# A change to a kernel

A Trainium2 kernel in raw Bass. Each change is traced through the code before it is run; then its result is given, and at the end why.

## The inputs

From the reference program:

~~~python
kernel_name = 'mk_flamingo_gated_d4_seqx_r8_d86fb1'
~~~

The reference program's inputs, by name, type and shape:

~~~text
x: float32 [1, 1024, 128]
ctx_1024: float32 [1, 6404, 128]
mask_Bx1x1xS2_if1: int32 [1, 1, 1, 6404]
mask_Bx1x1xS2_ik0: int32 [1, 1, 1, 6404]
mask_BxS2_bf0: bool [1, 6404]
g_xattn: float32 [4]
g_ffn: float32 [4]
L0_xattn_Wq: float32 [128, 128]
L0_xattn_bq: float32 [128]
L0_xattn_Wk: float32 [128, 128]
L0_xattn_bk: float32 [128]
L0_xattn_Wv: float32 [128, 128]
L0_xattn_bv: float32 [128]
L0_xattn_Wo: float32 [128, 128]
L0_xattn_bo: float32 [128]
L0_ffn_gate_w: float32 [16, 128]
L0_ffn_expert_bias: float32 [16]
L0_ffn_w_gate: float32 [16, 128, 128]
L0_ffn_w_up: float32 [16, 128, 128]
L0_ffn_w_down: float32 [16, 128, 128]
L0_ffn_shared_gate_w: float32 [128, 128]
L0_ffn_shared_up_w: float32 [128, 128]
L0_ffn_shared_down_w: float32 [128, 128]
L1_xattn_wq: float32 [128, 128]
L1_xattn_bq: float32 [128]
L1_xattn_wk: float32 [128, 128]
L1_xattn_bk: float32 [128]
L1_xattn_wv: float32 [128, 128]
L1_xattn_bv: float32 [128]
L1_xattn_wo: float32 [128, 128]
L1_xattn_bo: float32 [128]
L1_ffn_W_in: float32 [128, 512]
L1_ffn_b_in: float32 [512]
L1_ffn_W_out: float32 [512, 128]
L1_ffn_b_out: float32 [128]
L2_xattn_Wq: float32 [128, 128]
L2_xattn_bq: float32 [128]
L2_xattn_Wk: float32 [128, 128]
L2_xattn_bk: float32 [128]
L2_xattn_Wv: float32 [128, 128]
L2_xattn_bv: float32 [128]
L2_xattn_Wo: float32 [128, 128]
L2_xattn_bo: float32 [128]
L2_ffn_Wqkv: float32 [6, 128, 3072]
L2_ffn_q_scale: float32 [6, 64]
L2_ffn_k_scale: float32 [6, 64]
L2_ffn_Wo: float32 [6, 1024, 128]
L2_ffn_ln_g: float32 [6, 128]
L2_ffn_ln_b: float32 [6, 128]
L2_ffn_W1: float32 [6, 128, 682]
L2_ffn_b1: float32 [6, 682]
L2_ffn_W2: float32 [6, 341, 128]
L2_ffn_b2: float32 [6, 128]
L3_xattn_Wq: float32 [128, 128]
L3_xattn_bq: float32 [128]
L3_xattn_Wkv: float32 [128, 256]
L3_xattn_bkv: float32 [256]
L3_xattn_Wout: float32 [128, 128]
L3_xattn_bout: float32 [128]
L3_ffn_router_w: float32 [128, 8]
L3_ffn_w1: float32 [8, 128, 352]
L3_ffn_w3: float32 [8, 128, 352]
L3_ffn_w2: float32 [8, 352, 128]
~~~

## The kernel

This version passes the check below. Parts that the changes do not touch are left out, as marked.

~~~python
from contextlib import ExitStack
import numpy as np
import concourse.bass as bass
from concourse import mybir
ALU = mybir.AluOpType
ACT = mybir.ActivationFunctionType
AX = mybir.AxisListType.X
F32 = mybir.dt.float32
BF16 = mybir.dt.bfloat16
I32 = mybir.dt.int32
ds = bass.ds
P = 128
D = 128
N = 1024
NT = N // P
H = 16
HD = D // H
# ... lines 18 to 32 stand in the diff
NEG1 = -1e30
LOWEST = -3e38
EPS = 1e-5
QC = 512
NQC = N // QC
G = 4
# ... lines 39 to 43 left out
VW = HD + 1
class Memory:
    def __init__(self, nc, ctx, tag):
        self.nc, self.ctx, self.tag, self.sems = nc, ctx, tag, []
        ctx.callback(self.clear)
    def sb(self, name, shape, dt=F32):
        return self.ctx.enter_context(self.nc.sbuf_tensor(f"{self.tag}_{name}", shape, dt))
    def ps(self, name, shape, dt=F32):
        return self.ctx.enter_context(self.nc.psum_tensor(f"{self.tag}_{name}", shape, dt))
    def sem(self, name):
        self.sems.append(self.nc.alloc_semaphore(f"{self.tag}_{name}"))
        return self.sems[-1]
# ... lines 56 to 59 left out
def chain(eng, sem):
    count = [0]
    def link(ins):
        count[0] += 1
        ins.then_inc(sem, 1)
        eng.wait_ge(sem, count[0])
    return link
def settle(eng, sem):
    eng.sem_inc(sem, 1)
# ... lines 69 to 72 left out
        block = ctx.enter_context(nc.Block())
        @block.gpsimd
        def _(pool):
            pool.memset(ident[:, :], 0.0).then_inc(zeroed, 1)
            pool.wait_ge(zeroed, 1)
            pool.affine_select(out=ident[:, :], in_=ident[:, :], compare_op=ALU.not_equal, fill=1.0,
                               base=0, pattern=[[-1, P]], channel_multiplier=1)
# ... lines 80 to 82 left out
        loaded = m.sem("loaded")
        block = ctx.enter_context(nc.Block())
        @block.sync
        def _(sp):
            sp.dma_start(xs[:, :, :], x[0].rearrange("(t p) d -> p t d", p=P)).then_inc(loaded, 16)
            sp.wait_ge(loaded, 16)
def store_rows(nc, xs, out):
    with ExitStack() as ctx:
        m = Memory(nc, ctx, "storex")
        stored = m.sem("stored")
        block = ctx.enter_context(nc.Block())
        @block.sync
# ... lines 95 to 274 stand in the diff
        stats, aggr = m.sb("stats", [P, NT, 6]), m.sb("aggr", [P, NT, 2])
        eps, std, rstd = m.sb("eps", [P, 1]), m.sb("std", [P, NT, 1]), m.sb("rstd", [P, NT, 1])
        xn = m.sb("xn", [P, NT, D])
        tp = m.ps("tp", [P, NT, P])
        step, var_ready, std_ready = m.sem("step"), m.sem("var_ready"), m.sem("std_ready")
        normed, turned = m.sem("normed"), m.sem("turned")
        block = ctx.enter_context(nc.Block())
# ... lines 282 to 297 left out
        def _(act):
            act.wait_ge(var_ready, 1)
            act.activation(std[:, :, :], aggr[:, :, 1:2], ACT.Sqrt, bias=eps[:, 0:1]).then_inc(std_ready, 1)
            for half in range(2):
                act.wait_ge(turned, half + 1)
                act.copy(xT[:, half * 512:(half + 1) * 512],
                         tp[:, half * 4:half * 4 + 4, :].rearrange("p t c -> p (t c)"))
        @block.tensor
        def _(pe):
            for t in range(NT):
                pe.wait_ge(normed, t + 1)
                last = pe.transpose(tp[:, t, :], xn[:, t, :], ident[:, :])
                if t % 4 == 3:
                    last.then_inc(turned, 1)
def queries(nc, xT, wq, bq, scale, qst, tag):
    with ExitStack() as ctx:
# ... lines 314 to 320 stand in the diff
                                             m.sem("ready"), m.sem("stored"))
        aux_ready = m.sem("aux_ready")
        block = ctx.enter_context(nc.Block())
        @block.sync
        def _(sp):
            sp.dma_start(w[:, :], wq).then_inc(loaded, 16)
# ... lines 327 to 336 stand in the diff
            pool.memset(aux[:, :, 1, :], 0.0).then_inc(aux_ready, 1)
        @block.tensor
        def _(pe):
            pe.wait_ge(loaded, 32)
            for half in range(2):
                last = pe.matmul(ps[:, half * 512:(half + 1) * 512], w[:, :], xT[:, half * 512:(half + 1) * 512],
                                 start=True, stop=True)
            last.then_inc(done, 1)
        @block.vector
        def _(dve):
            link = chain(dve, step)
# ... lines 348 to 363 stand in the diff
    W = 192
    NW = KPAD // W
    CT = CH // W
    UNITS = H * NT
    LINKS = 2 * ROUNDS - 1
    SLACK = 5e-7
    FLOOR = 100.0
# ... lines 371 to 377 stand in the diff
        work = m.sb("work", [P, NW, 8])
        best = m.sb("best", [P, 4, TOPK])
        edge = m.sb("edge", [P, 2, UNITS])
        ones, eighth, flag = m.sb("ones", [P, 1]), m.sb("eighth", [P, 1]), m.sb("flag", [P, 2])
# ... lines 382 to 385 left out
        k_loaded = [m.sem(f"k_loaded{i}") for i in range(2)]
        settled, dve_settled = m.sem("settled"), m.sem("dve_settled")
        scored, copied, rows_free = m.sem("scored"), m.sem("copied"), m.sem("rows_free")
        cand_ready, merged, flagged, counted = m.sem("cand_ready"), m.sem("merged"), m.sem("flagged"), m.sem("counted")
        decided, searched, step = m.sem("decided"), m.sem("searched"), m.sem("step")
        eighth_ready = m.sem("eighth_ready")
        block = ctx.enter_context(nc.Block())
# ... lines 393 to 400 stand in the diff
            load(1, 1)
            with sp.Fori(1, H // 2) as hp:
                for par in range(2):
                    sp.wait_ge(scored, hp * (2 * NT * NCH) + (par - 1) * NT * NCH)
                    load(hp * 2 + par, par)
        @block.tensor
        def _(pe):
            def count_flags():
                pe.matmul(flags[:, :], flag[:, 0:1], ones[:, :], start=True, stop=False)
# ... lines 410 to 417 stand in the diff
                            unit = hp * (2 * NT) + t2 * 2 + (par * NT + half)
                            for c in range(NCH):
                                pe.wait_ge(copied, unit * NCH + (c + 1))
                                settle(pe, settled)
# ... lines 422 to 427 left out
                        pe.wait_ge(flagged, hp * (2 * NT) + t2 * 2 + (par * NT + 2))
# ... lines 429 to 526 left out
def set_shift(nc, top, qst, ident, tag):
    with ExitStack() as ctx:
        m = Memory(nc, ctx, tag)
        neg, rest = m.sb("neg", [P, P]), m.sb("rest", [P, P])
        parts = m.sb("parts", [P, 3, P], BF16)
        tp = m.ps("tp", [P, P])
        turned, step, ready, stored = m.sem("turned"), m.sem("step"), m.sem("ready"), m.sem("stored")
        block = ctx.enter_context(nc.Block())
        @block.tensor
        def _(pe):
            pe.transpose(tp[:, :], top[:, :], ident[:, :]).then_inc(turned, 1)
        @block.vector
        def _(dve):
            link = chain(dve, step)
            dve.wait_ge(turned, 1)
            link(dve.tensor_scalar(neg[:, :], tp[:, :], -1.0, None, ALU.mult))
            link(dve.tensor_copy(parts[:, 0, :], neg[:, :]))
            link(dve.tensor_tensor(rest[:, :], neg[:, :], parts[:, 0, :], ALU.subtract))
            link(dve.tensor_copy(parts[:, 1, :], rest[:, :]))
            dve.tensor_tensor(parts[:, 2, :], rest[:, :], parts[:, 1, :], ALU.subtract).then_inc(ready, 1)
        @block.sync
        def _(sp):
            sp.wait_ge(ready, 1)
            for i in range(3):
# ... lines 551 to 557 stand in the diff
    SLOTS = 3
    PROBS = 3
    HEADS_AT = 3
    with ExitStack() as ctx:
        m = Memory(nc, ctx, tag)
        kg = [m.sb(f"kg{i}", [P, 2, KPAD], BF16) for i in range(2)]
# ... lines 564 to 572 left out
        kg_loaded, qb_loaded = ([m.sem(f"{n}_loaded{i}") for i in range(2)] for n in ("kg", "qb"))
# ... lines 574 to 577 left out
        block = ctx.enter_context(nc.Block())
        @block.sync
# ... lines 580 to 588 stand in the diff
                    sp.dma_start(qb[u % 2][64 * (j % 2):64 * (j % 2) + ROWS, j // 2, :],
                                 qst[g * G + j, 0:ROWS, qc * QC:(qc + 1) * QC]).then_inc(qb_loaded[u % 2], 16)
            load_queries(0)
            load_keys(0)
            sp.dma_start(v_all[:, :, :, :], vst_l).then_inc(v_loaded, 16)
# ... lines 594 to 601 left out
        def _(pe):
            def scores(n):
                tile, pair = n // 2, n % 2
# ... lines 605 to 611 stand in the diff
                    rows = slice(64 * half, 64 * half + ROWS)
                    last = pe.matmul(score[n % SLOTS][:, half, :], kg[u // NQC % 2][rows, pair, k * P:(k + 1) * P],
                                     qb[u % 2][rows, pair, :], start=True, stop=True)
# ... lines 615 to 670 left out
        def _(dve):
            def heads(u):
# ... lines 673 to 677 left out
                dve.tensor_tensor(
                    att[:, qc * QT:(qc + 1) * QT, g * (G * HD):(g + 1) * (G * HD)].rearrange("p i (j d) -> p i j d", d=HD),
                    out[:, :, :, 0:HD], rden[:, :, :, :].to_broadcast([P, QT, G, HD]), ALU.mult).then_inc(att_ready, 1)
            dve.memset(lower[:, :], -LOWER).then_inc(cleared, 1)
            dve.memset(zeros[:, :], 0.0).then_inc(cleared, 1)
            for tile in range(TILES):
# ... lines 684 to 688 left out
                                             op1=ALU.mult).then_inc(kept, 1)
# ... lines 690 to 696 stand in the diff
    CW = 494
    NC = -(-S2 // CW)
# ... lines 699 to 703 left out
    with ExitStack() as ctx:
        m = Memory(nc, ctx, tag)
        kg = [m.sb(f"kg{i}", [P, 2, KPAD], BF16) for i in range(2)]
# ... lines 707 to 711 left out
        partial, neg, rest = m.sb("partial", [P, 2, ITEMS, NC]), m.sb("neg", [P, ITEMS]), m.sb("rest", [P, ITEMS])
# ... lines 713 to 717 left out
        row = [m.ps(f"row{i}", [P, QC]) for i in range(3)]
        kg_loaded, qn_loaded = ([m.sem(f"{n}_loaded{i}") for i in range(2)] for n in ("kg", "qn"))
# ... lines 720 to 724 left out
        block = ctx.enter_context(nc.Block())
# ... lines 726 to 737 left out
        @block.sync
# ... lines 739 to 747 stand in the diff
                    sp.dma_start(qn[u % 2][64 * (j % 2):64 * (j % 2) + ROWS, j // 2, :],
                                 qst[g * G + j, 0:ROWS, qc * QC:(qc + 1) * QC]).then_inc(qn_loaded[u % 2], 16)
# ... lines 750 to 752 left out
            sp.dma_start(v_all[:, :, :, :], vst_l).then_inc(v_loaded, 16)
# ... lines 754 to 762 left out
        def _(pe):
            def row_fills(tile, pairs):
                for n in pairs:
# ... lines 766 to 772 stand in the diff
                    for half in range(2):
                        u, item, c = (n + half) // FILLS, (n + half) % FILLS // (2 * NC), (n + half) % (2 * NC) // 2
                        pair, i = item // QT, item % QT
                        rows = slice(64 * half, 64 * half + ROWS)
# ... lines 777 to 926 left out
        w, bias, gt = m.sb("w", [P, D]), m.sb("bias", [P, D]), m.sb("gt", [P, 1])
# ... lines 928 to 932 left out
        loaded, gate_ready, turned, aT_ready, done, step = (
            m.sem("loaded"), m.sem("gate_ready"), m.sem("turned"), m.sem("aT_ready"), m.sem("done"), m.sem("step"))
        block = ctx.enter_context(nc.Block())
        @block.sync
        def _(sp):
            sp.dma_start(w[:, :], wo).then_inc(loaded, 16)
            sp.dma_start(bias[:, :], bo.partition_broadcast(P)).then_inc(loaded, 16)
            sp.dma_start(gt[:, :], gate.partition_broadcast(P)).then_inc(loaded, 16)
# ... lines 941 to 954 left out
        def _(act):
            act.wait_ge(loaded, 48)
            act.activation(th[:, :], gt[:, :], ACT.Tanh).then_inc(gate_ready, 1)
            for half in range(2):
                act.wait_ge(turned, half + 1)
                act.copy(aT[:, half * 4:half * 4 + 4, :], tp[:, half * 4:half * 4 + 4, :]).then_inc(aT_ready, 1)
# ... lines 961 to 971 left out
def route_sigmoid(nc, xT, gate_w, bias, ident, comb, tag):
    E, ROUTE_SCALE = L0_E, 2.826
# ... lines 974 to 983 left out
        loaded, logits_done, scores_ready, step, ready, turned, out_ready, stored = (
            m.sem("loaded"), m.sem("logits_done"), m.sem("scores_ready"), m.sem("step"), m.sem("ready"),
            m.sem("turned"), m.sem("out_ready"), m.sem("stored"))
        block = ctx.enter_context(nc.Block())
        @block.sync
        def _(sp):
            sp.dma_start(w[:, :], gate_w).then_inc(loaded, 16)
            sp.dma_start(b[:, :], bias.partition_broadcast(P)).then_inc(loaded, 16)
            sp.wait_ge(out_ready, 2)
            sp.dma_start(comb[0:E, :], combT[:, :]).then_inc(stored, 16)
            sp.dma_start(comb[E:E + 1, :], one[:, :]).then_inc(stored, 16)
            sp.wait_ge(stored, 32)
# ... lines 996 to 1006 left out
        def _(act):
            act.wait_ge(logits_done, 1)
            act.activation(score[:, :, :], logit[:, :, :], ACT.Sigmoid).then_inc(scores_ready, 1)
            act.wait_ge(turned, 1)
            act.copy(combT[:, :], tp[:, :]).then_inc(out_ready, 1)
# ... lines 1012 to 1031 left out
def route_top2(nc, xT, router_w, ident, comb, tag):
    E, DUMMY = L3_E, -3e38
# ... lines 1034 to 1041 left out
        ps, tp = m.ps("ps", [P, NT, E]), m.ps("tp", [E, N])
        loaded, logits_done, step, diff_ready, ex_ready, ready, turned, out_ready, stored = (
            m.sem("loaded"), m.sem("logits_done"), m.sem("step"), m.sem("diff_ready"), m.sem("ex_ready"),
            m.sem("ready"), m.sem("turned"), m.sem("out_ready"), m.sem("stored"))
        block = ctx.enter_context(nc.Block())
        @block.sync
        def _(sp):
            sp.dma_start(w[:, :], router_w).then_inc(loaded, 16)
            sp.wait_ge(out_ready, 1)
            sp.dma_start(comb[0:E, :], combT[:, :]).then_inc(stored, 16)
            sp.wait_ge(stored, 16)
# ... lines 1053 to 1063 left out
        def _(act):
            act.wait_ge(diff_ready, 1)
            act.activation(ex[:, :, :], diff[:, :, :], ACT.Exp).then_inc(ex_ready, 1)
            act.wait_ge(turned, 1)
            act.copy(combT[:, :], tp[:, :]).then_inc(out_ready, 1)
# ... lines 1069 to 1091 left out
def experts(nc, xT, comb, w_gate, w_up, w_down, E, C, yT, tag):
    S = 2 * C
    HALF = N // 2
# ... lines 1095 to 1107 left out
        loaded = [m.sem(f"loaded{i}") for i in range(2)]
# ... lines 1109 to 1112 left out
        block = ctx.enter_context(nc.Block())
# ... lines 1114 to 1190 left out
        loaded, gate_ready, turned = m.sem("loaded"), m.sem("gate_ready"), m.sem("turned")
        block = ctx.enter_context(nc.Block())
        @block.sync
        def _(sp):
            sp.dma_start(gt[:, :], gate.partition_broadcast(P)).then_inc(loaded, 16)
        @block.scalar
        def _(act):
            act.wait_ge(loaded, 16)
            act.activation(th[:, :], gt[:, :], ACT.Tanh).then_inc(gate_ready, 1)
        @block.tensor
        def _(pe):
            for t in range(NT):
                last = pe.transpose(tp[:, t, :], yT[:, t * P:(t + 1) * P], ident[:, :])
                if t % 4 == 3:
                    last.then_inc(turned, 1)
        @block.vector
        def _(dve):
            dve.wait_ge(gate_ready, 1)
            for t in range(NT):
                if t % 4 == 0:
                    dve.wait_ge(turned, t // 4 + 1)
                dve.scalar_tensor_tensor(out=xs[:, t, :], in0=tp[:, t, :], scalar=th[:, 0:1], in1=xs[:, t, :],
                                         op0=ALU.mult, op1=ALU.add)
ROUND = 12582912.0
def quantized_ffn(nc, xT, w_inT, b_in, w_out, b_out, ident, yT, tag):
    F = 512
    C, HALF = F // P, N // 2
# ... lines 1218 to 1224 left out
        ones = m.sb("ones", [1, P])
        xmax, row, xstep, xmul, xall = (m.sb("xmax", [P, 1]), m.sb("row", [1, 1]), m.sb("xstep", [P, 2]),
                                        m.sb("xmul", [P, 2]), m.sb("xall", [P, 1]))
# ... lines 1228 to 1234 left out
        hp = m.ps("hp", [P, 2, HALF])
        yp = m.ps("yp", [P, 2, HALF])
        loaded, step, asked, given, hid_ready, hp_ready, y_ready, ready = (
            m.sem("loaded"), m.sem("step"), m.sem("asked"), m.sem("given"), m.sem("hid_ready"),
            m.sem("hp_ready"), m.sem("y_ready"), m.sem("ready"))
        block = ctx.enter_context(nc.Block())
        @block.sync
        def _(sp):
            sp.dma_start(wi[:, :, :], w_inT.rearrange("(c p) d -> p c d", p=P)).then_inc(loaded, 16)
            sp.dma_start(wo[:, :, :], w_out.rearrange("(c p) d -> p c d", p=P)).then_inc(loaded, 16)
            sp.dma_start(bi[:, :], b_in).then_inc(loaded, 16)
            sp.dma_start(bo[:, :], b_out.unsqueeze(1)).then_inc(loaded, 16)
# ... lines 1247 to 1326 left out
        def _(act):
            act.wait_ge(loaded, 64)
            for c in range(C):
                for half in range(2):
                    act.wait_ge(hp_ready, 2 * c + half + 1)
                    act.activation(hid[:, c, half * HALF:(half + 1) * HALF], hp[:, half, :], ACT.Gelu,
                                   bias=bi[:, c:c + 1], scale=fs[:, c:c + 1]).then_inc(hid_ready, 1)
DEPTH = 6
LH, LD = 16, 64
PAIRS = LH // 2
WIN = 32
TQ = P - WIN
# ... lines 1339 to 1342 left out
def local_transformer(nc, zT, a, ident):
    HALF = N // 2
# ... lines 1345 to 1347 left out
    with ExitStack() as ctx:
# ... lines 1349 to 1359 left out
        wv, wo = m.sb("wv", [P, LH * LD]), m.sb("wo", [P, PAIRS, D])
# ... lines 1361 to 1383 left out
        block = ctx.enter_context(nc.Block())
# ... lines 1385 to 1650 left out
        def _(dve):
# ... lines 1652 to 1707 left out
            for layer in range(DEPTH):
# ... lines 1709 to 1760 left out
                for half in range(2):
                    cols = slice(half * HALF, (half + 1) * HALF)
                    dve.scalar_tensor_tensor(out=zT[:, cols], in0=bank[6 + half], scalar=bias2[:, layer:layer + 1],
                                             in1=zT[:, cols], op0=ALU.add, op1=ALU.add).then_inc(S["z_ready"], 1)
def rotary_tables():
# ... lines 1766 to 1771 left out
    power = (t - f(N // 2)) / f(WIN // 2)
    scale = base[None, :] ** power[:, None]
    freqs, scale = (np.concatenate([v, v], -1).T.astype(f) for v in (freqs, scale))
    sign = np.where(np.arange(LD) < LD // 2, -1.0, 1.0).astype(f)[:, None]
# ... lines 1776 to 1782 stand in the diff
    comb = nc.dram_tensor("comb", (L0_E + 1, N), F32, kind="Internal").ap()
    score_scale = [1.0 / np.sqrt(D)] + 3 * [1.0 / np.sqrt(HD)]
    with ExitStack() as ctx:
        m = Memory(nc, ctx, "g")
        ident, xs, xT = m.sb("ident", [P, P]), m.sb("xs", [P, NT, D]), m.sb("xT", [P, N])
        def attention(l):
            with ExitStack() as stage:
                s = Memory(nc, stage, f"x{l}")
                top, att = s.sb("top", [P, H * NT]), s.sb("att", [P, NT, D])
# ... lines 1792 to 1802 stand in the diff
                s = Memory(nc, stage, f"y{l}")
                norm_transpose(nc, xs, ident, xT, f"nf{l}")
                y = xT if l == 2 else s.sb("yT", [P, N])
# ... lines 1806 to 1814 left out
                    experts(nc, xT, comb, a["f3_wg"], a["f3_wu"], a["f3_wd"], L3_E, L3_C, y, "e3")
# ... lines 1816 to 1825 stand in the diff
        store_rows(nc, xs, out)
def host_layout(i):
    pad = KPAD - S2
# ... lines 1829 to 1832 left out
    m3 = np.pad(np.asarray(i["mask_BxS2_bf0"]).reshape(-1), (0, pad), constant_values=True).astype(np.int32)
    a["mask3"] = m3
    a["mask3t"] = f(m3.reshape(KT, P).T)
    valid = (np.arange(KPAD) < S2).astype(np.float32)
# ... lines 1837 to 1889 left out
~~~

## The check

Each version is built for the chip and then run in the instruction-level simulator with its race detector on. The run must end, and the outputs must be finite and agree with the reference within bounds. A version can fail by a data race, a semaphore race, a deadlock, NaN or inf, wrong values, a read of memory that it has not written, or a refusal by the build. The simulator fills memory that was never written with NaN and refuses most reads of bytes that still belong to an earlier tile.

## Change 1, to the kernel above

~~~diff
--- before.py
+++ after.py
@@ -18,15 +18,11 @@
 S2 = 6404
 KT = -(-S2 // P)
 KPAD = KT * P
-TB = 3
-NB = KT // TB
-BK = TB * P
-assert NB * TB == KT
 LAYERS = 4
-K_PARTS = (0, 1, 2, 0, 1, 0)
-Q_PARTS = (0, 0, 0, 1, 1, 2)
-NPROD = len(K_PARTS)
-AUX = NPROD * HD
+PARTS = 3
+KROWS = PARTS * HD
+PRODUCTS = ((0, 3), (1, 2), (2, 1))
+AUX = sum(n for _, n in PRODUCTS) * HD
 ROWS = AUX + 6
 HROWS = 64
 NEG0 = -1e20
@@ -95,180 +91,173 @@
         def _(sp):
             sp.dma_start(out[0].rearrange("(t p) d -> p t d", p=P), xs[:, :, :]).then_inc(stored, 16)
             sp.wait_ge(stored, 16)
-def mask_rows(nc, mask0, mask1, mask3, padneg, kmask, kst):
+def load_key_rows(sp, dst, kst_h, kmask_l, sem):
+    row = 0
+    for _, n in PRODUCTS:
+        sp.dma_start(dst[row:row + n * HD, :].rearrange("(d s) c -> d s c", s=n),
+                     kst_h.rearrange("(d s) c -> d s c", s=PARTS)[:, 0:n, :]).then_inc(sem, 16)
+        row += n * HD
+    sp.dma_start(dst[AUX:ROWS, :], kmask_l).then_inc(sem, 16)
+KEY_LOADS = 16 * (len(PRODUCTS) + 1)
+def context_keys_values(nc, a, kmask, kst, vst):
+    CB = 4 * P
+    NCB = -(-KPAD // CB)
     with ExitStack() as ctx:
-        m = Memory(nc, ctx, "mask")
-        m0, m1 = m.sb("m0", [KT, P], I32), m.sb("m1", [KT, P], I32)
-        m3 = m.sb("m3", [KT, P], I32)
+        m = Memory(nc, ctx, "kv")
+        m0, m1, mk3 = (m.sb(n, [KT, P], I32) for n in ("m0", "m1", "mk3"))
         add = m.sb("add", [KT, LAYERS, P])
-        mid, low = m.sb("mid", [KT, LAYERS, P]), m.sb("low", [KT, LAYERS, P])
-        rows = m.sb("rows", [KT, LAYERS, 6, P], BF16)
-        loaded, step, rows_ready = m.sem("loaded"), m.sem("step"), m.sem("rows_ready")
-        rows_stored, copied = m.sem("rows_stored"), m.sem("copied")
+        amid, alow = m.sb("amid", [KT, LAYERS, P]), m.sb("alow", [KT, LAYERS, P])
+        arows = m.sb("arows", [KT, LAYERS, 6, P], BF16)
+        c_all = m.sb("c_all", [P, KPAD])
+        wk_sb, wv_sb = m.sb("wk", [P, LAYERS, D]), m.sb("wv", [P, LAYERS, D])
+        bk_sb, bv_sb = m.sb("bk", [P, LAYERS]), m.sb("bv", [P, LAYERS, D])
+        valid, valid3, m3, keep3 = (m.sb("valid", [P, KT]), m.sb("valid3", [P, KT]),
+                                    m.sb("m3", [P, KT], I32), m.sb("keep3", [P, KT]))
+        kf, rest = [m.sb(f"kf{i}", [P, LAYERS, CB]) for i in range(2)], m.sb("rest", [P, LAYERS, CB])
+        parts = [m.sb(f"parts{i}", [P, LAYERS, PARTS, CB], BF16) for i in range(2)]
+        va = [m.sb(f"va{i}", [P, 4, LAYERS, H, VW]) for i in range(2)]
+        kps = [m.ps(f"kps{i}", [P, CB]) for i in range(LAYERS)]
+        vps = [m.ps(f"vps{i}", [P, LAYERS, D]) for i in range(4)]
+        masks_loaded, weights_loaded, valid_loaded = (m.sem("masks_loaded"), m.sem("weights_loaded"),
+                                                      m.sem("valid_loaded"))
+        ctx_loaded = [m.sem(f"ctx_loaded{i}") for i in range(NCB)]
+        step, rows_ready, rows_stored, keep_ready, valid_ready = (
+            m.sem("step"), m.sem("rows_ready"), m.sem("rows_stored"), m.sem("keep_ready"), m.sem("valid_ready"))
+        keys_done, keys_out, values_done, values_out = (m.sem("keys_done"), m.sem("keys_out"), m.sem("values_done"),
+                                                        m.sem("values_out"))
+        rest_ready, mid_ready, low_ready, ones_ready = (m.sem("rest_ready"), m.sem("mid_ready"), m.sem("low_ready"),
+                                                        m.sem("ones_ready"))
+        keys_stored, values_stored = ([m.sem(f"{n}_stored{i}") for i in range(2)] for n in ("keys", "values"))
         block = ctx.enter_context(nc.Block())
+        def width(b):
+            return min(CB, KPAD - b * CB)
+        def tiles(b):
+            return width(b) // P
         @block.sync
         def _(sp):
-            sp.dma_start(m0[:, :], mask0.rearrange("(t p) -> t p", p=P)).then_inc(loaded, 16)
-            sp.dma_start(m1[:, :], mask1.rearrange("(t p) -> t p", p=P)).then_inc(loaded, 16)
-            sp.dma_start(m3[:, :], mask3.rearrange("(t p) -> t p", p=P)).then_inc(loaded, 16)
-            sp.dma_start(add[:, 2, :], padneg.rearrange("(t p) -> t p", p=P)).then_inc(loaded, 16)
+            for layer in range(LAYERS):
+                sp.dma_start(wk_sb[:, layer, :], a[f"wk{layer}"]).then_inc(weights_loaded, 16)
+            for b in range(2):
+                cols = slice(b * CB, b * CB + width(b))
+                sp.dma_start(c_all[:, cols], a["ctxT"][:, cols]).then_inc(ctx_loaded[b], 16)
+            for layer in range(LAYERS):
+                sp.dma_start(bk_sb[:, layer:layer + 1], a[f"bk{layer}"].unsqueeze(1)).then_inc(weights_loaded, 16)
+                sp.dma_start(wv_sb[:, layer, :], a[f"wv{layer}"]).then_inc(weights_loaded, 16)
+                sp.dma_start(bv_sb[:, layer, :], a[f"bv{layer}"].partition_broadcast(P)).then_inc(weights_loaded, 16)
+            sp.dma_start(valid[:, :], a["valid"]).then_inc(valid_loaded, 16)
+            sp.dma_start(m3[:, :], a["mask3t"]).then_inc(valid_loaded, 16)
+            sp.dma_start(m0[:, :], a["mask0"].rearrange("(t p) -> t p", p=P)).then_inc(masks_loaded, 16)
+            sp.dma_start(m1[:, :], a["mask1"].rearrange("(t p) -> t p", p=P)).then_inc(masks_loaded, 16)
+            sp.dma_start(mk3[:, :], a["mask3"].rearrange("(t p) -> t p", p=P)).then_inc(masks_loaded, 16)
+            sp.dma_start(add[:, 2, :], a["padneg"].rearrange("(t p) -> t p", p=P)).then_inc(masks_loaded, 16)
+            for b in range(2, NCB):
+                cols = slice(b * CB, b * CB + width(b))
+                sp.dma_start(c_all[:, cols], a["ctxT"][:, cols]).then_inc(ctx_loaded[b], 16)
+            for b in range(NCB):
+                par, n = b % 2, width(b)
+                sp.wait_ge(low_ready, b + 1)
+                for layer in range(LAYERS):
+                    sp.dma_start(kst[layer, :, :, b * CB:b * CB + n].rearrange("h (d s) c -> (h d) s c", s=PARTS),
+                                 parts[par][:, layer, :, 0:n]).then_inc(keys_stored[par], 16)
+                sp.wait_ge(values_out, b * 4 + tiles(b))
+                sp.wait_ge(ones_ready, b + 1)
+                for layer in range(LAYERS):
+                    sp.dma_start(vst[layer, :, b * 4:b * 4 + tiles(b), :, :],
+                                 va[par][:, 0:tiles(b), layer, :, :]).then_inc(values_stored[par], 16)
             sp.wait_ge(rows_ready, 1)
             for layer in range(LAYERS):
                 sp.dma_start(kmask[layer].rearrange("r (t c) -> t r c", c=P),
-                             rows[:, layer, :, :]).then_inc(rows_stored, 16)
+                             arows[:, layer, :, :]).then_inc(rows_stored, 16)
             sp.wait_ge(rows_stored, 16 * LAYERS)
-            for layer in range(LAYERS):
-                for i in range(6):
-                    sp.dma_start(kst[layer, :, :, AUX + i, :], kmask[layer, i].rearrange(
-                        "(b c) -> b c", c=BK).unsqueeze(1).to_broadcast([NB, H, BK])).then_inc(copied, 16)
-            sp.wait_ge(copied, 16 * 6 * LAYERS)
+            for par in range(2):
+                sp.wait_ge(keys_stored[par], 16 * LAYERS * ((NCB + 1 - par) // 2))
+                sp.wait_ge(values_stored[par], 16 * LAYERS * ((NCB + 1 - par) // 2))
+        @block.tensor
+        def _(pe):
+            pe.wait_ge(weights_loaded, 16 * 4 * LAYERS)
+            for b in range(NCB):
+                n = width(b)
+                pe.wait_ge(ctx_loaded[b], 16)
+                for layer in range(LAYERS):
+                    if b:
+                        pe.wait_ge(keys_out, (b - 1) * LAYERS + layer + 1)
+                    pe.matmul(kps[layer][:, 0:n], wk_sb[:, layer, :], c_all[:, b * CB:b * CB + n], start=True,
+                              stop=True).then_inc(keys_done, 1)
+                for t in range(tiles(b)):
+                    if b:
+                        pe.wait_ge(values_out, (b - 1) * 4 + t + 1)
+                    pe.matmul(vps[t][:, :, :].rearrange("p l d -> p (l d)"),
+                              c_all[:, b * CB + t * P:b * CB + (t + 1) * P],
+                              wv_sb[:, :, :].rearrange("p l d -> p (l d)"), start=True,
+                              stop=True).then_inc(values_done, 1)
+        @block.scalar
+        def _(act):
+            act.wait_ge(weights_loaded, 16 * 4 * LAYERS)
+            for b in range(NCB):
+                par, n = b % 2, width(b)
+                if b >= 2:
+                    act.wait_ge(rest_ready, b - 1)
+                    act.wait_ge(low_ready, b - 1)
+                    act.wait_ge(keys_stored[par], 16 * LAYERS * (b // 2))
+                for layer in range(LAYERS):
+                    act.wait_ge(keys_done, b * LAYERS + layer + 1)
+                    act.activation(kf[par][:, layer, 0:n], kps[layer][:, 0:n], ACT.Identity,
+                                   bias=bk_sb[:, layer:layer + 1])
+                    act.activation(parts[par][:, layer, 0, 0:n], kps[layer][:, 0:n], ACT.Identity,
+                                   bias=bk_sb[:, layer:layer + 1]).then_inc(keys_out, 1)
+        @block.gpsimd
+        def _(pool):
+            pool.wait_ge(valid_ready, 1)
+            for b in range(NCB):
+                par, n = b % 2, width(b)
+                if b >= 2:
+                    pool.wait_ge(values_stored[par], 16 * LAYERS * (b // 2))
+                for layers, flag in ((slice(0, 3), valid), (slice(3, 4), valid3)):
+                    count = (layers.stop - layers.start) * H
+                    last = pool.tensor_copy(
+                        va[par][:, 0:tiles(b), layers, :, HD].rearrange("p t l h -> p t (l h)"),
+                        flag[:, b * 4:b * 4 + tiles(b)].unsqueeze(2).to_broadcast([P, tiles(b), count]))
+                last.then_inc(ones_ready, 1)
+                pool.wait_ge(rest_ready, b + 1)
+                pool.tensor_copy(parts[par][:, :, 1, 0:n], rest[:, :, 0:n]).then_inc(mid_ready, 1)
         @block.vector
         def _(dve):
-            link = chain(dve, step)
-            link(dve.memset(rows[:, :, :, :], 1.0))
-            dve.wait_ge(loaded, 64)
-            link(dve.tensor_scalar(add[:, 0, :], m0[:, :], 0.0, NEG0, ALU.is_equal, ALU.mult))
-            link(dve.tensor_scalar(add[:, 1, :], m1[:, :], NEG1, None, ALU.mult))
-            link(dve.tensor_scalar(add[:, 3, :], m3[:, :], NEG1, None, ALU.mult))
-            link(dve.tensor_copy(rows[:, :, 0, :], add[:, :, :]))
-            link(dve.tensor_tensor(mid[:, :, :], add[:, :, :], rows[:, :, 0, :], ALU.subtract))
-            link(dve.tensor_copy(rows[:, :, 2, :], mid[:, :, :]))
-            link(dve.tensor_tensor(low[:, :, :], mid[:, :, :], rows[:, :, 2, :], ALU.subtract))
-            dve.tensor_copy(rows[:, :, 4, :], low[:, :, :]).then_inc(rows_ready, 1)
-def context_keys_values(nc, ctxT, wk, bk, wv, bv, valid, mask3t, kst, vst):
-    with ExitStack() as ctx:
-        m = Memory(nc, ctx, "kv")
-        c_all = m.sb("c_all", [P, KPAD])
-        cur = [m.sb(f"cur{i}", [P, BK]) for i in range(2)]
-        wk_sb, wv_sb = m.sb("wk", [P, LAYERS, D]), m.sb("wv", [P, LAYERS * D])
-        bk_sb, bv_sb = m.sb("bk", [P, LAYERS]), m.sb("bv", [P, LAYERS * D])
-        valid_sb, valid3, m3, keep3 = (m.sb("valid", [P, KT]), m.sb("valid3", [P, KT]),
-                                       m.sb("m3", [P, KT], I32), m.sb("keep3", [P, KT]))
-        ones = m.sb("ones", [P, TB, H])
-        kf, rest = [m.sb(f"kf{i}", [P, LAYERS, BK]) for i in range(2)], m.sb("rest", [P, LAYERS, BK])
-        parts = [m.sb(f"parts{i}", [P, LAYERS, NPROD, BK], BF16) for i in range(2)]
-        va = [m.sb(f"va{i}", [P, LAYERS, TB, H, VW]) for i in range(2)]
-        kps, vps = m.ps("kps", [P, LAYERS, 512]), m.ps("vps", [P, TB, 512])
-        loaded, setup, pool_settled = m.sem("loaded"), m.sem("setup"), m.sem("pool_settled")
-        cur_ready, keys_done, values_done = m.sem("cur_ready"), m.sem("keys_done"), m.sem("values_done")
-        keys_out, rest_ready, mid_ready, low_ready = (m.sem("keys_out"), m.sem("rest_ready"),
-                                                      m.sem("mid_ready"), m.sem("low_ready"))
-        va_ready = m.sem("va_ready")
-        keys_stored, values_stored = ([m.sem(f"{n}_stored{i}") for i in range(2)] for n in ("keys", "values"))
-        parts_free, va_free = m.sem("parts_free"), m.sem("va_free")
-        KEY_STORES = 16 * LAYERS
-        VALUE_STORES = 16 * LAYERS
-        LOADS = 16 * (4 * LAYERS + 3)
-        block = ctx.enter_context(nc.Block())
-        def blocks(eng, one_block):
-            with eng.Fori(0, NB // 2) as i:
-                for par in range(2):
-                    one_block(i * 2 + par, i, par)
-            one_block(NB - 1, NB // 2, 0)
-        @block.sync
-        def _(sp):
-            sp.dma_start(c_all[:, :], ctxT).then_inc(loaded, 16)
-            for layer in range(LAYERS):
-                sp.dma_start(wk_sb[:, layer, :], wk[layer]).then_inc(loaded, 16)
-                sp.dma_start(wv_sb[:, layer * D:(layer + 1) * D], wv[layer]).then_inc(loaded, 16)
-                sp.dma_start(bk_sb[:, layer:layer + 1], bk[layer].unsqueeze(1)).then_inc(loaded, 16)
-                sp.dma_start(bv_sb[:, layer * D:(layer + 1) * D],
-                             bv[layer].partition_broadcast(P)).then_inc(loaded, 16)
-            sp.dma_start(valid_sb[:, :], valid).then_inc(loaded, 16)
-            sp.dma_start(m3[:, :], mask3t).then_inc(loaded, 16)
-            sp.sem_inc(parts_free, 1)
-            sp.sem_inc(va_free, 1)
-            sp.sem_inc(keys_stored[1], KEY_STORES)
-            sp.sem_inc(values_stored[1], VALUE_STORES)
-            def one_block(b, i, par):
-                sp.wait_ge(low_ready, b + 1)
-                for layer in range(LAYERS):
-                    dst = kst[layer, ds(b, 1), :, 0:AUX, :].rearrange("o h (d s) c -> (o h) d (s c)", s=NPROD)
-                    sp.dma_start(dst, parts[par][:, layer, :, :].rearrange("p s c -> p (s c)")).then_inc(
-                        keys_stored[par], 16)
-                sp.wait_ge(va_ready, b + 2)
-                for layer in range(LAYERS):
-                    dst = vst[layer, :, ds(b * TB, TB), :, :].rearrange("p t h w -> p (t h w)")
-                    sp.dma_start(dst, va[par][:, layer, :, :, :].rearrange("p t h w -> p (t h w)")).then_inc(
-                        values_stored[par], 16)
-                sp.wait_ge(keys_stored[1 - par], KEY_STORES * (i + 1))
-                sp.sem_inc(parts_free, 1)
-                sp.wait_ge(values_stored[1 - par], VALUE_STORES * (i + 1))
-                sp.sem_inc(va_free, 1)
-            blocks(sp, one_block)
-            sp.wait_ge(keys_stored[0], KEY_STORES * (NB // 2 + 1))
-            sp.wait_ge(values_stored[0], VALUE_STORES * (NB // 2 + 1))
-        @block.tensor
-        def _(pe):
-            pe.wait_ge(loaded, LOADS)
-            pe.sem_inc(va_ready, 1)
-            def one_block(b, i, par):
-                pe.wait_ge(cur_ready, b + 1)
-                pe.wait_ge(keys_out, b + 1)
-                for layer in range(LAYERS):
-                    last = pe.matmul(kps[:, layer, 0:BK], wk_sb[:, layer, :], cur[par][:, :], start=True, stop=True)
-                last.then_inc(keys_done, 1)
-                pe.wait_ge(va_ready, b + 1)
-                for t in range(TB):
-                    last = pe.matmul(vps[:, t, :], cur[par][:, t * P:(t + 1) * P], wv_sb[:, :], start=True, stop=True)
-                last.then_inc(values_done, 1)
-            blocks(pe, one_block)
-        @block.scalar
-        def _(act):
-            act.wait_ge(loaded, LOADS)
-            act.sem_inc(keys_out, 1)
-            def one_block(b, i, par):
-                act.wait_ge(keys_done, b + 1)
-                act.wait_ge(parts_free, b + 1)
-                for layer in range(LAYERS):
-                    act.activation(kf[par][:, layer, :], kps[:, layer, 0:BK], ACT.Identity,
-                                   bias=bk_sb[:, layer:layer + 1])
-                    last = act.activation(parts[par][:, layer, 0, :], kps[:, layer, 0:BK], ACT.Identity,
-                                          bias=bk_sb[:, layer:layer + 1])
-                last.then_inc(keys_out, 1)
-            blocks(act, one_block)
-        @block.gpsimd
-        def _(pool):
-            def one_block(b, i, par):
-                pool.wait_ge(rest_ready, b + 1)
-                settle(pool, pool_settled)
-                pool.tensor_copy(parts[par][:, :, 1, :], rest[:, :, :]).then_inc(mid_ready, 1)
-            blocks(pool, one_block)
-        @block.vector
-        def _(dve):
-            link = chain(dve, setup)
-            dve.wait_ge(loaded, LOADS)
-            link(dve.tensor_scalar(keep3[:, :], m3[:, :], 0.0, None, ALU.is_equal))
-            link(dve.tensor_tensor(valid3[:, :], keep3[:, :], valid_sb[:, :], ALU.mult))
-            link(dve.memset(ones[:, :, :], 1.0))
-            dve.tensor_copy(cur[0][:, :], c_all[:, 0:BK]).then_inc(cur_ready, 1)
-            def one_block(b, i, par):
-                if not isinstance(b, int):
-                    dve.tensor_copy(cur[1 - par][:, :], c_all[:, ds(b * BK + BK, BK)]).then_inc(cur_ready, 1)
-                dve.wait_ge(keys_out, b + 2)
-                dve.tensor_tensor(rest[:, :, :], kf[par][:, :, :], parts[par][:, :, 0, :],
+            def masks():
+                link = chain(dve, step)
+                link(dve.memset(arows[:, :, :, :], 1.0))
+                dve.wait_ge(masks_loaded, 64)
+                link(dve.tensor_scalar(add[:, 0, :], m0[:, :], 0.0, NEG0, ALU.is_equal, ALU.mult))
+                link(dve.tensor_scalar(add[:, 1, :], m1[:, :], NEG1, None, ALU.mult))
+                link(dve.tensor_scalar(add[:, 3, :], mk3[:, :], NEG1, None, ALU.mult))
+                link(dve.tensor_copy(arows[:, :, 0, :], add[:, :, :]))
+                link(dve.tensor_tensor(amid[:, :, :], add[:, :, :], arows[:, :, 0, :], ALU.subtract))
+                link(dve.tensor_copy(arows[:, :, 2, :], amid[:, :, :]))
+                link(dve.tensor_tensor(alow[:, :, :], amid[:, :, :], arows[:, :, 2, :], ALU.subtract))
+                dve.tensor_copy(arows[:, :, 4, :], alow[:, :, :]).then_inc(rows_ready, 1)
+            dve.wait_ge(valid_loaded, 32)
+            dve.tensor_scalar(keep3[:, :], m3[:, :], 0.0, None, ALU.is_equal).then_inc(keep_ready, 1)
+            dve.wait_ge(keep_ready, 1)
+            dve.tensor_tensor(valid3[:, :], keep3[:, :], valid[:, :], ALU.mult).then_inc(valid_ready, 1)
+            dve.wait_ge(weights_loaded, 16 * 4 * LAYERS)
+            for b in range(NCB):
+                par, n = b % 2, width(b)
+                dve.wait_ge(keys_out, (b + 1) * LAYERS)
+                dve.tensor_tensor(rest[:, :, 0:n], kf[par][:, :, 0:n], parts[par][:, :, 0, 0:n],
                                   ALU.subtract).then_inc(rest_ready, 1)
-                dve.tensor_copy(parts[par][:, :, 3, :], parts[par][:, :, 0, :])
-                dve.tensor_copy(parts[par][:, :, 5, :], parts[par][:, :, 0, :])
+                if b >= 2:
+                    dve.wait_ge(values_stored[par], 16 * LAYERS * (b // 2))
+                for t in range(tiles(b)):
+                    dve.wait_ge(values_done, b * 4 + t + 1)
+                    dve.scalar_tensor_tensor(
+                        out=va[par][:, t, :, :, 0:HD].rearrange("p l h d -> p (l h) d"),
+                        in0=bv_sb[:, :, :].rearrange("p l (h d) -> p (l h) d", h=H),
+                        scalar=valid[:, b * 4 + t:b * 4 + t + 1],
+                        in1=vps[t][:, :, :].rearrange("p l (h d) -> p (l h) d", h=H),
+                        op0=ALU.mult, op1=ALU.add).then_inc(values_out, 1)
                 dve.wait_ge(mid_ready, b + 1)
-                dve.tensor_copy(parts[par][:, :, 4, :], parts[par][:, :, 1, :])
-                dve.tensor_tensor(parts[par][:, :, 2, :], rest[:, :, :], parts[par][:, :, 1, :],
+                dve.tensor_tensor(parts[par][:, :, 2, 0:n], rest[:, :, 0:n], parts[par][:, :, 1, 0:n],
                                   ALU.subtract).then_inc(low_ready, 1)
-                dve.wait_ge(values_done, b + 1)
-                dve.wait_ge(va_free, b + 1)
-                for t in range(TB):
-                    for layer in range(LAYERS):
-                        dve.scalar_tensor_tensor(
-                            out=va[par][:, layer, t, :, 0:HD],
-                            in0=bv_sb[:, layer * D:(layer + 1) * D].rearrange("p (h d) -> p h d", h=H),
-                            scalar=valid_sb[:, ds(b * TB + t, 1)],
-                            in1=vps[:, t, layer * D:(layer + 1) * D].rearrange("p (h d) -> p h d", h=H),
-                            op0=ALU.mult, op1=ALU.add)
-                        last = dve.tensor_scalar(va[par][:, layer, t, :, HD:VW], ones[:, t, :].unsqueeze(2),
-                                                 (valid3 if layer == 3 else valid_sb)[:, ds(b * TB + t, 1)],
-                                                 None, ALU.mult)
-                last.then_inc(va_ready, 1)
-            blocks(dve, one_block)
+            masks()
 def norm_transpose(nc, xs, ident, xT, tag):
     with ExitStack() as ctx:
         m = Memory(nc, ctx, tag)
@@ -314,7 +303,7 @@
         m = Memory(nc, ctx, tag)
         w, bias = m.sb("w", [P, D]), m.sb("bias", [P, 1])
         qf, rest = m.sb("qf", [P, N]), m.sb("rest", [P, N])
-        parts = m.sb("parts", [P, NPROD, N], BF16)
+        parts = m.sb("parts", [P, PARTS, N], BF16)
         aux = m.sb("aux", [H, 3, 2, N], BF16)
         ps = m.ps("ps", [P, N])
         loaded, done, step, ready, stored = (m.sem("loaded"), m.sem("done"), m.sem("step"),
@@ -327,10 +316,14 @@
             sp.dma_start(bias[:, :], bq.unsqueeze(1)).then_inc(loaded, 16)
             sp.wait_ge(aux_ready, 2)
             sp.dma_start(qst[:, AUX:ROWS, :], aux[:, :, :, :].rearrange("h a b n -> h (a b) n")).then_inc(stored, 16)
-            sp.wait_ge(ready, 1)
-            sp.dma_start(qst[:, 0:AUX, :].rearrange("h (d s) n -> h d (s n)", s=NPROD),
-                         parts[:, :, :].rearrange("p s n -> p (s n)")).then_inc(stored, 16)
-            sp.wait_ge(stored, 32)
+            row = 0
+            for part, n in PRODUCTS:
+                sp.wait_ge(ready, part + 1)
+                for s in range(n):
+                    sp.dma_start(qst[:, row:row + n * HD, :].rearrange("h (d s) n -> h d s n", s=n)[:, :, s, :],
+                                 parts[:, part, :]).then_inc(stored, 16)
+                row += n * HD
+            sp.wait_ge(stored, 16 * 7)
         @block.gpsimd
         def _(pool):
             pool.memset(aux[:, :, 0, :], 1.0).then_inc(aux_ready, 1)
@@ -348,16 +341,15 @@
             dve.wait_ge(loaded, 32)
             dve.wait_ge(done, 1)
             link(dve.tensor_scalar(qf[:, :], ps[:, :], bias[:, 0:1], scale, ALU.add, ALU.mult))
-            link(dve.tensor_copy(parts[:, 0, :], qf[:, :]))
-            dve.tensor_copy(parts[:, 1, :], parts[:, 0, :])
-            dve.tensor_copy(parts[:, 2, :], parts[:, 0, :])
+            dve.tensor_copy(parts[:, 0, :], qf[:, :]).then_inc(ready, 1)
+            dve.wait_ge(ready, 1)
             link(dve.tensor_tensor(rest[:, :], qf[:, :], parts[:, 0, :], ALU.subtract))
-            link(dve.tensor_copy(parts[:, 3, :], rest[:, :]))
-            dve.tensor_copy(parts[:, 4, :], parts[:, 3, :])
-            dve.tensor_tensor(parts[:, 5, :], rest[:, :], parts[:, 3, :], ALU.subtract).then_inc(ready, 1)
+            dve.tensor_copy(parts[:, 1, :], rest[:, :]).then_inc(ready, 1)
+            dve.wait_ge(ready, 2)
+            dve.tensor_tensor(parts[:, 2, :], rest[:, :], parts[:, 1, :], ALU.subtract).then_inc(ready, 1)
 TOPK = 32
 ROUNDS = TOPK // 8
-def row_threshold(nc, kst_l, qst, top, ident, tag):
+def row_threshold(nc, kst_l, kmask_l, qst, top, ident, tag):
     BANKS = 3
     CH = BANKS * 512
     NCH = -(-KPAD // CH)
@@ -371,7 +363,7 @@
     assert NW * W == KPAD and CT * W == CH and 4 * LINKS + 3 < NW
     with ExitStack() as ctx:
         m = Memory(nc, ctx, tag)
-        kb = [m.sb(f"kb{i}", [ROWS, NB, BK], BF16) for i in range(2)]
+        kb = [m.sb(f"kb{i}", [ROWS, KPAD], BF16) for i in range(2)]
         qb = [m.sb(f"qb{i}", [ROWS, N], BF16) for i in range(2)]
         rows = [m.sb(f"rows{i}", [P, KPAD]) for i in range(4)]
         cand = [m.sb(f"cand{i}", [P, NW, 8]) for i in range(2)]
@@ -393,8 +385,7 @@
         @block.sync
         def _(sp):
             def load(h, par):
-                sp.dma_start(kb[par][:, :, :], kst_l[:, ds(h, 1), 0:ROWS, :].rearrange(
-                    "b o r c -> (o r) b c")).then_inc(k_loaded[par], 16)
+                load_key_rows(sp, kb[par], kst_l[ds(h, 1), :, :].rearrange("o r c -> (o r) c"), kmask_l, k_loaded[par])
                 sp.dma_start(qb[par][:, :], qst[ds(h, 1), 0:ROWS, :].rearrange(
                     "o r n -> (o r) n")).then_inc(k_loaded[par], 16)
             load(0, 0)
@@ -410,8 +401,8 @@
                 pe.matmul(flags[:, :], flag[:, 1:2], ones[:, :], start=False, stop=True).then_inc(counted, 1)
             with pe.Fori(0, H // 2) as hp:
                 for par in range(2):
-                    keys = kb[par][:, :, :].rearrange("r b c -> r (b c)")
-                    pe.wait_ge(k_loaded[par], hp * 32 + 32)
+                    keys = kb[par]
+                    pe.wait_ge(k_loaded[par], hp * (KEY_LOADS + 16) + (KEY_LOADS + 16))
                     settle(pe, settled)
                     with pe.Fori(0, NT // 2) as t2:
                         for half in range(2):
@@ -551,7 +542,7 @@
                 sp.dma_start(qst[:, AUX + 2 * i + 1, :].rearrange("h (t c) -> h t c", c=P),
                              parts[:, i, :]).then_inc(stored, 16)
             sp.wait_ge(stored, 48)
-def attend_to_top(nc, kst_l, vst_l, qst, ident, att, tag):
+def attend_to_top(nc, kst_l, kmask_l, vst_l, qst, ident, att, tag):
     UNITS = NG * NQC
     QT = QC // P
     TILES = UNITS * KT
@@ -580,9 +571,8 @@
         def _(sp):
             def load_keys(g):
                 for j in range(G):
-                    sp.dma_start(kg[g % 2][64 * (j % 2):64 * (j % 2) + ROWS, j // 2, :].rearrange(
-                        "r (b c) -> r b c", c=BK), kst_l[:, g * G + j, 0:ROWS, :].rearrange("b r c -> r b c")).then_inc(
-                            kg_loaded[g % 2], 16)
+                    load_key_rows(sp, kg[g % 2][64 * (j % 2):64 * (j % 2) + ROWS, j // 2, :], kst_l[g * G + j], kmask_l,
+                                  kg_loaded[g % 2])
             def load_queries(u):
                 g, qc = u // NQC, u % NQC
                 for j in range(G):
@@ -605,7 +595,7 @@
                 u, k = tile // KT, tile % KT
                 if pair == 0 and k == 0:
                     pe.wait_ge(qb_loaded[u % 2], 64 * (u // 2 + 1))
-                    pe.wait_ge(kg_loaded[u // NQC % 2], 64 * (u // NQC // 2 + 1))
+                    pe.wait_ge(kg_loaded[u // NQC % 2], G * KEY_LOADS * (u // NQC // 2 + 1))
                 if n >= SLOTS:
                     pe.wait_ge(kept, n - SLOTS + 1)
                 for half in range(2):
@@ -690,7 +680,7 @@
                 if tile % KT == HEADS_AT and tile > KT:
                     heads(tile // KT - 1)
             heads(UNITS - 1)
-def attend_with_max(nc, kst_l, vst_l, qst, ident, att, tag):
+def attend_with_max(nc, kst_l, kmask_l, vst_l, qst, ident, att, tag):
     UNITS = NG * NQC
     QT = QC // P
     ITEMS = G * QT
@@ -739,9 +729,8 @@
         def _(sp):
             def load_keys(g):
                 for j in range(G):
-                    sp.dma_start(kg[g % 2][64 * (j % 2):64 * (j % 2) + ROWS, j // 2, :].rearrange(
-                        "r (b c) -> r b c", c=BK), kst_l[:, g * G + j, 0:ROWS, :].rearrange("b r c -> r b c")).then_inc(
-                            kg_loaded[g % 2], 16)
+                    load_key_rows(sp, kg[g % 2][64 * (j % 2):64 * (j % 2) + ROWS, j // 2, :], kst_l[g * G + j], kmask_l,
+                                  kg_loaded[g % 2])
             def load_queries(u):
                 g, qc = u // NQC, u % NQC
                 for j in range(G):
@@ -766,7 +755,7 @@
                     if n % FILLS == 0:
                         u = n // FILLS
                         pe.wait_ge(qn_loaded[u % 2], 64 * (u // 2 + 1))
-                        pe.wait_ge(kg_loaded[u // NQC % 2], 64 * (u // NQC // 2 + 1))
+                        pe.wait_ge(kg_loaded[u // NQC % 2], G * KEY_LOADS * (u // NQC // 2 + 1))
                     use = bank_use(n, tile)
                     if use >= 2:
                         pe.wait_ge(reduced, use - 1)
@@ -1776,7 +1765,7 @@
     cos, sin = np.cos(freqs), np.sin(freqs) * sign
     return np.stack([cos * scale * f(8.0), sin * scale * f(8.0), cos / scale, sin / scale]).astype(f)
 def program(nc, a, out):
-    kst = nc.dram_tensor("kst", (LAYERS, NB, H, HROWS, BK), BF16, kind="Internal").ap()
+    kst = nc.dram_tensor("kst", (LAYERS, H, KROWS, KPAD), BF16, kind="Internal").ap()
     kmask = nc.dram_tensor("kmask", (LAYERS, 6, KPAD), BF16, kind="Internal").ap()
     vst = nc.dram_tensor("vst", (LAYERS, P, KT, H, VW), F32, kind="Internal").ap()
     qst = nc.dram_tensor("qst", (H, HROWS, N), BF16, kind="Internal").ap()
@@ -1792,11 +1781,11 @@
                 norm_transpose(nc, xs, ident, xT, f"n{l}")
                 queries(nc, xT, a[f"wq{l}"], a[f"bq{l}"], float(score_scale[l]), qst, f"q{l}")
                 if l == 2:
-                    row_threshold(nc, kst[l], qst, top, ident, f"m{l}")
+                    row_threshold(nc, kst[l], kmask[l], qst, top, ident, f"m{l}")
                     set_shift(nc, top, qst, ident, f"s{l}")
-                    attend_to_top(nc, kst[l], vst[l], qst, ident, att, f"a{l}")
+                    attend_to_top(nc, kst[l], kmask[l], vst[l], qst, ident, att, f"a{l}")
                 else:
-                    attend_with_max(nc, kst[l], vst[l], qst, ident, att, f"a{l}")
+                    attend_with_max(nc, kst[l], kmask[l], vst[l], qst, ident, att, f"a{l}")
                 project(nc, att, a[f"wo{l}"], a[f"bo{l}"], a["g_xattn"][l:l + 1], xs, ident, f"p{l}")
         def feed_forward(l):
             with ExitStack() as stage:
@@ -1816,10 +1805,7 @@
                 add_gated(nc, y, a["g_ffn"][l:l + 1], xs, ident, f"u{l}")
         make_identity(nc, ident)
         load_rows(nc, a["x"], xs)
-        mask_rows(nc, a["mask0"], a["mask1"], a["mask3"], a["padneg"], kmask, kst)
-        context_keys_values(nc, a["ctxT"], [a[f"wk{l}"] for l in range(4)], [a[f"bk{l}"] for l in range(4)],
-                            [a[f"wv{l}"] for l in range(4)], [a[f"bv{l}"] for l in range(4)], a["valid"],
-                            a["mask3t"], kst, vst)
+        context_keys_values(nc, a, kmask, kst, vst)
         for l in range(LAYERS):
             attention(l)
             feed_forward(l)
~~~

### Trace

**Step 1. Hunks in order.**
- Constants: TB, NB, BK and NPROD go. PARTS=3, KROWS=24, PRODUCTS, AUX=(3+2+1)*8=48, ROWS=54.
- `mask_rows` and `context_keys_values` merge: new SBUF tiles, eight PSUM tiles, new semaphores, 13 static blocks. `load_key_rows` is new.
- `queries`: `parts` has three planes; seven stores on `stored`; `ready` counts to 3.
- `row_threshold`: `kb` becomes [54, 6528], loaded by `load_key_rows`; waits step by KEY_LOADS+16.
- `attend_to_top` and `attend_with_max`: `kg` loads and `kg_loaded` counts change.
- `program`: `kst` becomes (4, 16, 24, 6528); `kmask[l]` is passed along.

**Step 2. Sizes.** KT=51, KPAD=6528, CB=512, NCB=13. `width(12)`=384 and `tiles(12)`=3; all other blocks have 4 tiles. SBUF bytes per partition: c_all 26112, kf 16384, rest 8192, parts 24576, va 18432, weights and bv about 6 KiB, mask tiles about 14 KiB. About 115 KB in all, plus xs, xT and ident: far from the limit. PSUM: `kps` four tiles of 2 KiB and `vps` four of [128,4,128] fp32 = 2 KiB, exactly eight banks. The visible outer tiles hold no PSUM.

**Step 3. Loads.** `weights_loaded` gets 4+12 DMAs = 256, equal to `16 * 4 * LAYERS`. `valid_loaded` gets 32 and `masks_loaded` 64, both waited in full. `ctx_loaded[b]` is one semaphore per DMA, waited at 16. No partial count is used, which fits the DMA rule in the Trainium skill's page "DMA: Bandwidth & Descriptors".

**Step 4. Key path.** Can PE overwrite `kps[layer]` while ScalarE reads it? At b=1, layer 0, PE waits `keys_out` >= 1, posted by the second activation, behind the first on a strict FIFO. At b=12, layer 3: 11*4+4=48, the last of block 11. Closed.
- `kf[par]` at b=2: `act.wait_ge(rest_ready, b - 1)` is 1, block 0's subtract.
- `parts[par]` at b=2: `keys_stored[0]` >= 64, block 0's four stores. Block 2's stores cannot contribute, since they wait on `low_ready` 3, downstream of this wait. At b=12: 64*6=384 from blocks 0,2,4,6,8,10.
- Planes 1 and 2 are written by Pool and VectorE, which do not wait on `keys_stored`; ScalarE's wait reaches them through `keys_out` and then `rest_ready`.

**Step 5. `rest` is single.** VectorE writes it at block b+1; Pool read it at block b. `dve.wait_ge(mid_ready, b + 1)` stands before the low subtract of block b, so Pool is finished. VectorE's low subtract also read it, earlier on the same queue; this is write after read with the next subtract behind it on a strict FIFO, held besides by the engine's drain. The read of `rest` by the low subtract is ordered through Pool. The removed `settle(pool, ...)` belonged to a loop that no longer exists; `rest_ready` itself remains.

**Step 6. Value path.** `vps[t]` at b=1, t=0 waits `values_out` 1; at b=12, t=2 it waits 44+3=47, which is tile 2 of block 11. `values_done` at b=12 runs 49..51, and SP waits 48+3=51. `va[par]` at b=2: both VectorE and Pool wait `values_stored[0]` >= 64. Do Pool and VectorE collide in `va`? Pool writes element HD=8 of each 9-element group, VectorE elements 0..7: disjoint whole words. SP waits both `values_out` and `ones_ready`. Pool's two copies share one increment on the second; each Q7 core handles them in order, and completion needs all cores.

**Step 7. Operand legality.** The Pool output merges l (stride 144) and h (stride 9, count 16), a legal merge, and is [P,tiles,48] or [P,tiles,16]; the input is broadcast to that. It touches no PSUM. The VectorE output [P,64,8] merges the same way, with one PSUM input. Each matmul output is one bank. `valid_ready` follows VectorE's wait on `valid_loaded`, so Pool reads loaded `valid` and `valid3`.

**Step 8. Deadlock?** SP issues all loads without waiting. In block b VectorE posts rest, values, low; SP then stores keys and values. Block b's waits on stores refer to b-2. PE's waits refer to b-1. Nothing points forward. Final waits: par 0 has 7 blocks ((13+1)//2), par 1 has 6 (13//2). The masks run after VectorE's last block and SP waits `rows_ready` after its loop. `arows` is wholly set and planes 0, 2, 4 replaced; `add` is fully written before use. `kmask` is complete at 64.

**Step 9. Layout agreement.** Store: `"h (d s) c -> (h d) s c"` has h stride 24 rows and d stride 3 rows with count 8, so 128 merged rows match feature partition h*8+d. Keys: product (0,3) fills rows 0..23 with k parts 0,1,2 per d; (1,2) rows 24..39 with k parts 0,1; (2,1) rows 40..47 with part 0. Queries put q part 0, 1, 2 at those same rows with the same `(d s)` order. The six products equal the removed K_PARTS/Q_PARTS pairs. Mask rows 48..53 keep their order. All 54 rows are filled; the 13 blocks cover 6528 columns. No unwritten read results.

**Step 10. `load_key_rows` destination.** `dst[row:row + n * HD, :].rearrange("(d s) c -> d s c", s=n)` splits the SBUF partition axis: for n=3, steps of 3 rows (8) and 1 row (3). Is this legal? "DMA: Bandwidth & Descriptors" says a non-leading SBUF dim that steps whole partitions builds and runs but mis-addresses on the chip. Here the two dims are adjacent and in order, so they collapse to one partition dim of 24, 16 or 8 rows, unlike the page's transposed example. The DMA need not have equal shapes: the removed query store paired [16,8,...] with [128,...], so a collapsed form is expressible. Whether the lowering collapses it is not printed. This remains the open risk.

**Step 11. Query semaphores.** `ready` 1, 2, 3 follow planes 0, 1, 2; SP waits `part + 1`. The VectorE read of plane 0 waits `ready` 1, of `rest` waits `step` 2, and of plane 1 waits `ready` 2. Stores: one aux plus 3+2+1 = 7, waited at 112.

**Step 12. Load counts.** KEY_LOADS=64. `k_loaded[par]` per head is 64+16=80, waited as hp*80+80; the next load waits for `scored`, after PE passed the previous value. `kg_loaded` per group is 4*64=256, matching `G * KEY_LOADS * (...)`. The group schedule stands in omitted lines, as do other possible uses of the removed names.

**Step 13. Weighing.** No race, cycle, count error or layout mismatch follows from the printed lines. The riskiest access is the split partition destination of `load_key_rows`; its order-preserving, collapsible split with equal element order supports it, though the lowering is unseen. The forecast is a pass, with wrong values or a refusal from that DMA as the main alternative.

Verdict before the run: it passes the check (chance of passing: 73 in 100).

### Result

The version was refused by the build.

~~~text
AssertionError: Cannot rearrange SBTensorHandle or PSumTensorHandle across different partitions
  line 728, in attend_with_max: @block.sync
  line 741, in _: load_keys(0)
  line 732, in load_keys: load_key_rows(sp, kg[g % 2][64 * (j % 2):64 * (j % 2) + ROWS, j // 2, :], kst_l[g * G + j], kmask_l,
  line 97, in load_key_rows: sp.dma_start(dst[row:row + n * HD, :].rearrange("(d s) c -> d s c", s=n),
~~~

## Trying a fix

Step 10 found this: in `load_key_rows`, called from `load_keys(0)` at line 741, line 97 splits the partition axis of SBUF `dst`, which the build refuses. The repair must leave `n * HD` destination rows whole and split only the DRAM source; mending the helper also cures its `row_threshold` and `attend_to_top` calls.

~~~diff
--- before.py
+++ after.py
@@ -95,5 +95,5 @@
     row = 0
     for _, n in PRODUCTS:
-        sp.dma_start(dst[row:row + n * HD, :].rearrange("(d s) c -> d s c", s=n),
+        sp.dma_start(dst[row:row + n * HD, :],
                      kst_h.rearrange("(d s) c -> d s c", s=PARTS)[:, 0:n, :]).then_inc(sem, 16)
         row += n * HD
~~~

The destination keeps 24, 16 or 8 whole rows, and the source's 8 by `n` rows run in the same order, so contents and counts stay. The risk is the unequal shapes; `queries` already pairs [16, 8, N] with [128, N], and the build passed it before reaching line 741. Left-out uses of `keys = kb[par]` or a race in the new `context_keys_values` could still show, but a pass is more likely. Chance of passing: 80 in 100.

The patched version failed with a data race.

~~~text
RaceCondition: Single-core race (core 0)
WRITE(kv_rest) without proper synchronization with prior op READ(kv_rest) which is DVE instruction #8, but this WRITE is only synchronized with DVE instructions through #3.
Prior Instruction I-793 : DVE TensorTensor wait:S[kv_mid_ready]>=1 out=[dt.bfloat16@kv_parts0_set+1024:[[6144, 128], [1536, 4], [1, 512]]] in=[dt.float32@kv_rest_set:[[2048, 128], [1, 2048]], dt.bfloat16@kv_parts0_set+512:[[6144, 128], [1536, 4], [1, 512]]] op=AluOpType.subtract  update:S[kv_low_ready]++1
Current Instruction I-795 : DVE TensorTensor wait:S[kv_keys_out]>=8 out=[dt.float32@kv_rest_set:[[2048, 128], [1, 2048]]] in=[dt.float32@kv_kf1_set:[[2048, 128], [1, 2048]], dt.bfloat16@kv_parts1_set:[[6144, 128], [1536, 4], [1, 512]]] op=AluOpType.subtract  update:S[kv_rest_ready]++1
~~~

### A second try, on top of the first

The first fault is gone: the kernel now builds, and a race that the refusal hid shows, so the first cause holds. In VectorE's loop, #1 and #2 make `keep3` and `valid3`, #3 writes `rest` for block 0, #4 to #7 fill the four value tiles, and #8 is the low subtract, which reads `rest`. The next instruction with a hazard is block 1's write of the single `rest`. Its wait, `keys_out` >= 8, reaches back only to #3. `mid_ready` orders Pool's read, not VectorE's own; step 5 relied there on queue order and the drain. The write needs the completion of #8, already posted on `low_ready`: a wait for count `b` supplies it. In the new block's other reused tiles, printed waits reach the earlier uses.

~~~diff
--- before.py
+++ after.py
@@ -242,4 +242,6 @@
             for b in range(NCB):
                 par, n = b % 2, width(b)
+                if b:
+                    dve.wait_ge(low_ready, b)
                 dve.wait_ge(keys_out, (b + 1) * LAYERS)
                 dve.tensor_tensor(rest[:, :, 0:n], kf[par][:, :, 0:n], parts[par][:, :, 0, 0:n],
~~~

Before block `b` the low subtracts have posted exactly `b` increments, so the new wait orders #8 before block 1's write, likewise later, and cannot deadlock, since it looks back on its own queue. No count or tile changes. `queries` already waits between dependent steps. What remains is a later hazard in the stages not yet simulated, such as the attention loads with their new counts, or a value mismatch; both look less likely than a pass. Chance of passing: 84 in 100.

The patched version passed the check.

The passing run confirms both edits together: the unsplit destination rows with their counts, and the wait on `low_ready` that cures the race for the check. It does not show that a chip would corrupt `rest` without that wait, and the patched version was not run on a chip. The second try misread where #3 comes from: at block 1 the wait for `keys_out` >= 8 leads back to no VectorE instruction. VectorE's earlier wait for `mid_ready` >= 1, on #8, reaches #3, since Pool waited on `rest_ready` before its copy. The missing order and its cure are as stated there. The order is no more than the single `rest` needs. The wait would serve equally after the one on `keys_out`.

## Why change 1 failed

The builder judges the view when `rearrange` is called on the SBUF operand, before any DMA is formed. That the split of the partitions would collapse back in order does not count. Before the change the printed SBUF views left the partition axis whole, and regrouped rows stood on the DRAM side. The Trainium skill's SBUF page states a related principle, that a compute operand's partitions come from dim 0 alone. Its DMA page says that a comparable view with partition steps in a later dim builds, whereas here the builder refused it.

The second rule comes from the race detector. A VectorE overwrite has to be ordered, by a wait or an explicit drain, after an earlier read of the same bytes, even when both are on VectorE's queue. Before the change a longer path gave that order: SP waited on `low_ready` before it raised `parts_free`, and ScalarE waited on `parts_free` before the `keys_out` increment that admitted the next subtract. The change keeps one `rest` but lets ScalarE's waits lag two blocks, so that path no longer covers the block just before.

On a chip. The build refuses this version, so no program exists and nothing reaches a chip.

The trace in hindsight. Step 10 stood at the exact line and asked the right question, then let it go: "they collapse to one partition dim of 24, 16 or 8 rows". It assumed that a lowering would judge the finished pattern.

Its evidence, the removed query store, split only the DRAM `qst`; the SBUF side `parts[:, :, :].rearrange("p s n -> p (s n)")` kept `p` whole. The removed loads of `kg` likewise used `"r (b c) -> r b c"`, splitting free columns only. No other printed SBUF rearrange divides the partition axis, which marked this one as new and unsupported.

Step 13 then carried the unproven collapse into the verdict, and its claim that no race follows from the printed lines was wrong as well.

Step 5 reached the second fault and excused it: "write after read with the next subtract behind it on a strict FIFO, held besides by the engine's drain". The check did not accept those grounds. The path through Pool orders Pool's own read of `rest` before the next write, and the low subtract's read after the write it needs; it does not order that read before the next write. With one `rest`, the count to look for was a wait on `low_ready`, which the patched version adds.

To carry over. When a change adds a `rearrange` to an SBUF or PSUM operand, check that the partition axis stays whole even if the split would collapse back in order. A row regrouping belongs on the DRAM side of the DMA. When a compute engine rewrites a tile in every block, look for a semaphore wait that covers each reader, those on the writer's own engine included (for these an explicit drain serves too).
